# A change to a kernel

A Trainium2 kernel in raw Bass. Each change is traced through the code before it is run; then its result is given, and at the end why.

## The kernel

This version passes the check below. Parts that the changes do not touch are left out, as marked.

~~~python
from contextlib import ExitStack
import concourse.bass as bass
from concourse import mybir
F32 = mybir.dt.float32
F32R = mybir.dt.float32r
U32 = mybir.dt.uint32
I32 = mybir.dt.int32
BF16 = mybir.dt.bfloat16
ALU = mybir.AluOpType
ACT = mybir.ActivationFunctionType
AX_X = mybir.AxisListType.X
P = 128
EPS = 1e-5
L2_EPS = 1e-12
SCALE = 16.0
TOPK = 4
def build(nc, x, wq, wkv, wout, g_norm, g_out, wr_t, r_bias, aff_t, w1_t, b1, w2_t, b2, w_expert, w_shared, ident_in, tri_in, iota_in, out):
    B, N, D = x.shape
    HID = wq.shape[1]
    DH = P
    HEADS = HID // DH
    E = wr_t.shape[1]
    ND = w2_t.shape[1]
    F = P // 2
# ... lines 25 to 27 left out
    TOK = B * N
    TT = N // P
    KC = D // P
    TILES = TOK // P
    HP = HEADS // 2
    PAIR = 2 * N
    GT = 4
    NG = TILES // GT
    NB = TOK * TOPK // P + E
    SLOTS = NB * P
    DUOS = NB // 2
    assert TT == 2 and KC == 2 and HP == 8 and PAIR == 512
    x_rows = x.rearrange("b (t p) d -> p (b t) d", p=P)
    out_rows = out.rearrange("b (t p) d -> p (b t) d", p=P)
    slot_x = nc.dram_tensor("slot_x", (SLOTS, D), F32, kind="Internal").ap()
    slot_y = nc.dram_tensor("slot_y", (SLOTS, D), F32, kind="Internal").ap()
    block_expert = nc.dram_tensor("block_expert", (NB, 1), U32, kind="Internal").ap()
    with ExitStack() as whole:
        def sem(name):
            return whole.enter_context(nc.semaphore(name))
        def sbuf(ctx, name, shape, dt=F32):
            return ctx.enter_context(nc.sbuf_tensor(name, shape, dt))
        def psum(ctx, name, shape, dt=F32):
            return ctx.enter_context(nc.psum_tensor(name, shape, dt))
        def bcast(a, shape):
            return a.to_broadcast(shape)
        x_sb = sbuf(whole, "x_sb", [P, TILES, D])
        xn_t = sbuf(whole, "xn_t", [P, KC, TOK])
        attn_out = sbuf(whole, "attn_out", [P, TILES, D])
        ident = sbuf(whole, "ident", [P, P])
        slots = sbuf(whole, "slots", [P, TILES, TOPK], U32)
        gates = sbuf(whole, "gates", [P, TILES, TOPK])
        minus_half = sbuf(whole, "minus_half", [P, 8])
        spare = sbuf(whole, "spare", [P, 8])
        attention = ExitStack()
        xa_t = sbuf(attention, "xa_t", [P, KC, TOK])
        wq_hi = sbuf(attention, "wq_hi", [P, KC, HID], F32R)
        wq_lo = sbuf(attention, "wq_lo", [P, KC, HID], F32R)
        wkv_hi = sbuf(attention, "wkv_hi", [P, KC, 2 * DH], F32R)
        wkv_lo = sbuf(attention, "wkv_lo", [P, KC, 2 * DH], F32R)
        wo_hi = sbuf(attention, "wo_hi", [P, HEADS, D], F32R)
        wo_lo = sbuf(attention, "wo_lo", [P, HEADS, D], F32R)
        g_out_b = sbuf(attention, "g_out_b", [P, D])
# ... lines 71 to 79 stand in the diff
        b1_sb = sbuf(prep, "b1_sb", [P, 1])
        w2_sb = sbuf(prep, "w2_sb", [P, ND])
        b2_b = sbuf(prep, "b2_b", [P, ND])
# ... lines 83 to 92 stand in the diff
        task = sbuf(prep, "task", [P, B, ND])
        task_s = sbuf(prep, "task_s", [P, B])
        dom = sbuf(prep, "dom", [P, B, E])
        dom_part = sbuf(prep, "dom_part", [P, B, E])
        choice = sbuf(prep, "choice", [P, TILES, E])
# ... lines 98 to 104 stand in the diff
        tri_b = sbuf(prep, "tri_b", [P, P], BF16)
        ones_b = sbuf(prep, "ones_b", [P, P], BF16)
        count_i = sbuf(prep, "count_i", [P, E], I32)
        blocks_i = sbuf(prep, "blocks_i", [P, E], I32)
        blocks = sbuf(prep, "blocks", [P, E])
        ends = [sbuf(prep, f"ends{k}", [P, E]) for k in range(2)]
        slot_f = sbuf(prep, "slot_f", [P, TILES, TOPK])
        picked = sbuf(prep, "picked", [P, TILES, TOPK])
        row = sbuf(prep, "row", [P, 3, TILES])
        block_no = sbuf(prep, "block_no", [P, 1])
        owner = sbuf(prep, "owner", [P, 1])
        owner_i = sbuf(prep, "owner_i", [P, 1], U32)
# ... lines 117 to 126 stand in the diff
        ps_count = psum(prep_ps, "ps_count", [P, E])
        x_loaded = sem("x_loaded")
        const_loaded = sem("const_loaded")
        wq_loaded = sem("wq_loaded")
        wkv_loaded = sem("wkv_loaded")
        wo_loaded = sem("wo_loaded")
        half_set = sem("half_set")
        ln_step = sem("ln_step")
        var_ready = sem("var_ready")
        rstd_ready = sem("rstd_ready")
# ... lines 137 to 146 stand in the diff
        h1_ready = sem("h1_ready")
# ... lines 148 to 167 stand in the diff
                for b in range(B):
                    sp.dma_start(x_sb[:, b * TT:(b + 1) * TT, :], x_rows[:, b * TT:(b + 1) * TT, :]).then_inc(x_loaded, 16)
                sp.dma_start(wq_raw, wq.rearrange("(c p) n -> p c n", p=P)).then_inc(wq_loaded, 16)
# ... lines 171 to 176 stand in the diff
                sp.dma_start(block_expert, owner_i[:, :]).then_inc(owner_stored, 16)
                sp.wait_ge(owner_stored, 16)
                sp.wait_ge(slots_cleared, 16 * (SLOTS // (8 * P)))
            @block.scalar
            def _(act):
                def row_b(a, n):
                    return a.unsqueeze(0).to_broadcast([P, n])
                act.dma_start(ident[:, :], ident_in).then_inc(const_loaded, 16)
                act.dma_start(g_col[:, :], g_norm).then_inc(const_loaded, 16)
                act.dma_start(wr_sb[:, :, :], wr_t.rearrange("(c p) e -> p c e", p=P)).then_inc(const_loaded, 16)
                act.dma_start(w1_sb[:, :, :], w1_t.rearrange("(c p) e -> p c e", p=P)).then_inc(const_loaded, 16)
                act.dma_start(b1_sb[:, :], b1).then_inc(const_loaded, 16)
                act.dma_start(w2_sb[:, :], w2_t).then_inc(const_loaded, 16)
                act.dma_start(b2_b[:, :], row_b(b2, ND)).then_inc(const_loaded, 16)
                act.dma_start(rbias_b[:, :], row_b(r_bias, E)).then_inc(const_loaded, 16)
                act.dma_start(iota_b[:, :], row_b(iota_in[0:E], E)).then_inc(const_loaded, 16)
                act.dma_start(g_out_b[:, :], row_b(g_out, D)).then_inc(const_loaded, 16)
# ... lines 194 to 263 stand in the diff
                pe.wait_ge(h1_ready, 1)
# ... lines 265 to 272 stand in the diff
                    nc.tensor.matmul(ps_rank[:, tiles, :], ones_b[:, :], before_b[:, tiles, :], start=False, stop=True)
# ... lines 274 to 326 stand in the diff
                nc.vector.tensor_tensor(task[:, :, :], task[:, :, :], bcast(task_s[:, :].unsqueeze(2), [P, B, ND]), ALU.subtract).then_inc(task_max, 1)
                dve.wait_ge(task_exp, 1)
                then(nc.vector.tensor_reduce(task_s[:, :], task[:, :, :], AX_X, ALU.add))
                then(nc.vector.reciprocal(task_s[:, :], task_s[:, :]))
                then(nc.vector.scalar_tensor_tensor(task[:, :, :], task[:, :, :], 0.5, bcast(task_s[:, :].unsqueeze(2), [P, B, ND]), ALU.mult, ALU.mult))
                for a in range(ND):
                    dst = dom if a == 0 else dom_part
                    then(nc.vector.tensor_tensor(dst[:, :, :], bcast(task[:, :, a].unsqueeze(2), [P, B, E]),
# ... lines 335 to 375 stand in the diff
                then(nc.vector.tensor_copy(blocks[:, :], blocks_i[:, :]))
                then(nc.vector.tensor_copy(ends[0][:, :], blocks[:, :]))
                a, step = 0, 1
                while step < E:
                    nc.vector.tensor_copy(ends[1 - a][:, 0:step], ends[a][:, 0:step])
                    then(nc.vector.tensor_tensor(ends[1 - a][:, step:E], ends[a][:, step:E], ends[a][:, 0:E - step], ALU.add))
                    a, step = 1 - a, 2 * step
                last_end = ends[a]
                then(nc.vector.tensor_scalar(ends[1 - a][:, :], last_end[:, :], block_no[:, 0:1], None, ALU.is_le))
# ... lines 385 to 396 stand in the diff
        work = ExitStack()
        xs_hi = sbuf(work, "xs_hi", [P, KC, N], F32R)
        xs_lo = sbuf(work, "xs_lo", [P, KC, N], F32R)
        kv_rows = sbuf(work, "kv_rows", [P, TT, 2 * DH])
        k_sq = sbuf(work, "k_sq", [P, TT, DH])
        k_norm = sbuf(work, "k_norm", [P, TT, DH])
        kt_hi = sbuf(work, "kt_hi", [P, N], F32R)
        kt_lo = sbuf(work, "kt_lo", [P, N], F32R)
        v_hi = sbuf(work, "v_hi", [P, TT, DH], F32R)
        v_lo = sbuf(work, "v_lo", [P, TT, DH], F32R)
        QT = 2 * TT
        pick_f = sbuf(work, "pick_f", [P, QT, QT])
        pick_row = sbuf(work, "pick_row", [P, QT, QT], F32R)
        q_sq = sbuf(work, "q_sq", [P, 4, DH])
        q_sum = sbuf(work, "q_sum", [P, 4])
        q_var = sbuf(work, "q_var", [P, 4])
        q_scale = sbuf(work, "q_scale", [P, 4])
        k_sum = sbuf(work, "k_sum", [P, 2])
        k_var = sbuf(work, "k_var", [P, 2])
        k_scale = sbuf(work, "k_scale", [P, 2])
        q_norm = sbuf(work, "q_norm", [P, TT, 2, DH])
        qt_hi = sbuf(work, "qt_hi", [P, 2, PAIR], F32R)
        qt_lo = sbuf(work, "qt_lo", [P, 2, PAIR], F32R)
        w_f = sbuf(work, "w_f", [P, TT, PAIR])
        w_hi = sbuf(work, "w_hi", [P, 2, TT, PAIR], F32R)
        w_lo = sbuf(work, "w_lo", [P, 2, TT, PAIR], F32R)
# ... lines 423 to 430 left out
        row_stage = sbuf(work, "row_stage", [P, 2, D])
        slot_stage = sbuf(work, "slot_stage", [P, 2, TOPK], U32)
        work_ps = ExitStack()
        ps_q = psum(work_ps, "ps_q", [P, TT, 2, DH])
        ps_t = psum(work_ps, "ps_t", [P, PAIR])
        ps_s = psum(work_ps, "ps_s", [P, TT, PAIR])
        ps_av = psum(work_ps, "ps_av", [P, PAIR])
        ps_sum = psum(work_ps, "ps_sum", [P, 512])
        ps_acc = psum(work_ps, "ps_acc", [P, 2, TT, D])
# ... lines 440 to 507 left out
        with nc.Block() as block:
            @block.tensor
            def _(pe):
# ... lines 511 to 514 left out
                def step(b, hp):
# ... lines 516 to 593 left out
                    if live(b, hp, 3):
                        pe.wait_ge(sums_copied, u - 2)
                        nc.tensor.transpose(sum_turned, w_sums[:, :], ident[:, :]).then_inc(sums_turned, 1)
# ... lines 597 to 612 left out
            def _(act):
                def step(b, hp):
                    u = HP * b + hp
                    if hp == 0 and started(b):
# ... lines 617 to 619 left out
                        nc.scalar.activation(xs_hi[:, :, :], xa_t[:, :, cols], ACT.Copy).then_inc(xs_hi_ready, 1)
# ... lines 621 to 626 left out
                    if hp == 1 and started(b):
                        act.wait_ge(k_turned, b + 1)
                        nc.scalar.activation(kt_hi[:, :], ps_t[:, 0:N], ACT.Copy).then_inc(kt_hi_ready, 1)
                    if live(b, hp, 2):
# ... lines 631 to 633 left out
                        nc.scalar.activation(w_hi[:, hp % 2, :, :], w_f[:, :, :], ACT.Copy).then_inc(w_hi_ready, 1)
                    if live(b, hp, 3):
# ... lines 636 to 638 left out
                        nc.scalar.activation(ot_hi[:, (hp + 1) % 2, :], ps_av[:, :], ACT.Copy).then_inc(ot_hi_ready, 1)
                    if hp == 2 and started(b):
                        if not first(b):
                            act.wait_ge(av_done, HP * b)
                        nc.scalar.activation(v_hi[:, :, :], kv_rows[:, :, DH:2 * DH], ACT.Copy).then_inc(v_hi_ready, 1)
                    if live(b, hp, 3):
# ... lines 645 to 647 left out
                        nc.scalar.activation(w_sums[0:QT, :], sum_rows, ACT.Copy).then_inc(sums_copied, 1)
                    if live(b, hp, 1):
# ... lines 650 to 652 left out
                        nc.scalar.activation(qt_hi[:, (hp + 1) % 2, :], ps_t[:, :], ACT.Copy).then_inc(qt_hi_ready, 1)
                    if hp == 0 and started(b):
# ... lines 655 to 658 left out
                        nc.scalar.activation(kv_rows[:, :, :], ps_acc[:, 0, :, :], ACT.Copy).then_inc(kv_copied, 1)
# ... lines 660 to 668 left out
            def _(dve):
# ... lines 670 to 677 left out
                def batch_rows(b, t, count):
                    at = b * TT + t
                    return attn_out[:, at:at + count, :] if isinstance(at, int) else attn_out[:, bass.ds(at, count), :]
                def step(b, hp):
                    u = HP * b + hp
                    if hp == 0 and started(b):
                        dve.wait_ge(xs_hi_ready, b + 1)
                        cols = slice(b * N, (b + 1) * N) if isinstance(b, int) else bass.ds(b * N, N)
                        nc.vector.tensor_tensor(xs_lo[:, :, :], xa_t[:, :, cols], xs_hi[:, :, :].bitcast(F32), ALU.subtract).then_inc(xs_ready, 1)
# ... lines 687 to 693 left out
                    if hp == 5 and not first(b):
# ... lines 695 to 701 left out
                        nc.vector.tensor_tensor(rows, rows, bcast(g_out_b[:, :].unsqueeze(1), [P, TT, D]), ALU.mult).then_inc(out_normed, 1)
                    if hp == 1 and started(b):
                        dve.wait_ge(kt_hi_ready, b + 1)
                        nc.vector.tensor_tensor(kt_lo[:, :], ps_t[:, 0:N], kt_hi[:, :].bitcast(F32), ALU.subtract).then_inc(kt_lo_ready, 1)
                    if live(b, hp, 2):
                        dve.wait_ge(w_hi_ready, u - 1)
                        i = hp % 2
                        nc.vector.tensor_tensor(w_lo[:, i, :, :], w_f[:, :, :], w_hi[:, i, :, :].bitcast(F32), ALU.subtract).then_inc(w_lo_ready, 1)
                    if live(b, hp, 3):
                        i = (hp + 1) % 2
                        dve.wait_ge(ot_hi_ready, u - 2)
                        nc.vector.tensor_tensor(ot_lo[:, i, :], ps_av[:, :], ot_hi[:, i, :].bitcast(F32), ALU.subtract).then_inc(ot_lo_ready, 1)
                    if live(b, hp, 1):
                        i = (hp + 1) % 2
                        dve.wait_ge(qt_hi_ready, u)
                        nc.vector.tensor_tensor(qt_lo[:, i, :], ps_t[:, :], qt_hi[:, i, :].bitcast(F32), ALU.subtract).then_inc(qt_lo_ready, 1)
                    if hp == 0 and started(b):
                        dve.wait_ge(ksq_ready, b + 1)
                        nc.vector.tensor_reduce(k_sum[:, :], k_sq[:, :, :], AX_X, ALU.add).then_inc(k_link, 1)
                        dve.wait_ge(k_link, b + 1)
                        nc.vector.tensor_scalar(k_var[:, :], k_sum[:, :], 1.0 / SCALE, L2_EPS / SCALE, ALU.mult, ALU.add).then_inc(ksum_ready, 1)
                    if started(b):
                        dve.wait_ge(qsq_ready, u + 1)
                        nc.vector.tensor_reduce(q_sum[:, :], q_sq[:, :, :], AX_X, ALU.add).then_inc(q_link, 1)
# ... lines 726 to 738 left out
                    if live(b, hp, 4):
# ... lines 740 to 744 left out
                        for h in range(2):
                            for t in range(TT):
                                rows = batch_rows(of, t, 1).rearrange("p t d -> p (t d)")
                                scale = w_rec[:, hp % 2, h * TT + t:h * TT + t + 1]
# ... lines 749 to 781 left out
            def _(pool):
                def step(b, hp):
                    u = HP * b + hp
                    if hp == 0 and started(b):
                        pool.wait_ge(ksum_ready, b + 1)
                        nc.gpsimd.tensor_tensor(k_scale[:, :], k_var[:, :], minus_half[:, 0:2], ALU.pow).then_inc(kscale_ready, 1)
                    if hp == 2 and started(b):
                        pool.wait_ge(v_hi_ready, b + 1)
                        nc.gpsimd.tensor_tensor(v_lo[:, :, :], kv_rows[:, :, DH:2 * DH], v_hi[:, :, :].bitcast(F32), ALU.subtract).then_inc(v_ready, 1)
                    if started(b):
                        i, k = hp // SEND, hp % SEND
                        pool.wait_ge(rows_staged, 2 * b + i + 1)
                        pool.wait_ge(qsum_ready, u + 1)
                        nc.gpsimd.tensor_tensor(q_scale[:, :], q_var[:, :], minus_half[:, 0:4], ALU.pow).then_inc(qscale_ready, 1)
                        nc.gpsimd.indirect_dma_start(slot_x, bass.IndirectOffsetOnAxis(slot_stage[:, i, k:k + 1], 0), row_stage[:, i, :], None).then_inc(rows_sent[i], 16)
                    if hp == 4 and not first(b):
                        pool.wait_ge(ovar_ready, b)
                        nc.gpsimd.tensor_tensor(o_rstd[:, :], o_var[:, :], minus_half[:, 0:TT], ALU.pow).then_inc(orstd_ready, 1)
# ... lines 800 to 879 left out
        with nc.Block() as block:
            @block.sync
            def _(sp):
# ... lines 883 to 887 left out
                def step(d, i, j):
                    if on(d, 4):
                        sp.wait_ge(xe_turned, d - 3)
                    src = slots_of[d] if isinstance(d, int) else slots_of[bass.ds(d, 1)].rearrange("j p k d -> p (j k) d")
                    sp.dma_start(x_in[:, i, :, :], src).then_inc(xe_loaded[i], 16)
                    if on(d, 4):
                        sp.wait_ge(we_lo_ready, d - 3)
                    for k in range(2):
                        at = owners[0:1, 2 * d + k:2 * d + k + 1] if isinstance(d, int) else owners[0:1, bass.ds(2 * d + k, 1)]
                        e = sp.value_load(at, min_val=0, max_val=E - 1)
                        sp.dma_start(we_raw[:, i, k, :], w_expert[bass.ds(e, 1)].rearrange("e p n -> p (e n)")).then_inc(we_loaded[i], 16)
# ... lines 899 to 901 left out
            def _(pe):
# ... lines 903 to 938 left out
                def step(d, i, j):
# ... lines 940 to 949 left out
                    if on(d, 3):
# ... lines 951 to 955 left out
                        for k in range(2):
                            cols = slice(k * P, (k + 1) * P)
                            dst = ps_y[1 - n][:, k, :]
# ... lines 959 to 961 left out
                    if on(d, 1):
# ... lines 963 to 970 left out
                        for k in range(2):
                            cols = slice(k * P, (k + 1) * P)
                            dst = ps_gu[1 - n][:, cols]
# ... lines 974 to 983 left out
            def _(act):
# ... lines 985 to 993 left out
                def step(d, i, j):
                    n = i % 2
                    early = isinstance(j, int) and j == 0
                    if i == 0 and on(d, 0):
                        if not early:
                            act.wait_ge(su_done, j)
                        cols = slice(j * P, (j + 1) * P) if isinstance(j, int) else bass.ds(j * P, P)
                        nc.scalar.activation(xh[:, :, :], xn_t[:, :, cols], ACT.Copy).then_inc(xh_ready, 1)
                    if i == 1 and on(d, 0):
                        act.wait_ge(sg_done, j + 1)
                        if not early:
                            act.wait_ge(shid_ready, j)
                        nc.scalar.activation(gate_s[:, :], ps_sg[:, :], ACT.Silu).then_inc(sgate_ready, 1)
                    if i == 3 and on(d, 0):
                        act.wait_ge(shid_turned, j + 1)
                        if not early:
                            act.wait_ge(sy_done, j)
                        nc.scalar.activation(hs_hi[:, :, :].rearrange("p h t -> p (h t)"), ps_sg[:, :], ACT.Copy).then_inc(hs_hi_ready, 1)
                    if on(d, 2):
                        act.wait_ge(gu_done, d - 1)
                        if on(d, 4):
                            act.wait_ge(hid_ready, d - 3)
                        nc.scalar.activation(gate_e[F:P, n, :], ps_gu[n][0:F, 0:2 * P], ACT.Silu).then_inc(gate_ready, 1)
                    if on(d, 0):
                        act.wait_ge(xe_turned, d + 1)
                        nc.scalar.activation(xe_hi[:, n, :, :], ps_x[n][:, :, :], ACT.Copy).then_inc(xe_hi_ready, 1)
                    if on(d, 2):
                        act.wait_ge(hid_ready, d - 1)
                        if on(d, 4):
                            act.wait_ge(y_done, d - 3)
                        nc.scalar.activation(he[0:F, n, :], hid_e[:, n, :], ACT.Copy).then_inc(he_hi_ready, 1)
                    if on(d, -1):
                        split_weights(d + 1, (i + 1) % WBUF, j + (i + 1) // WBUF)
                    if on(d, 4):
                        act.wait_ge(y_copied, d - 3)
                        dst = slot_y.rearrange("(j k p) d -> j p k d", k=2, p=P)
                        dst = dst[d - 4] if isinstance(d, int) else dst[bass.ds(d - 4, 1)].rearrange("j p k d -> p (j k) d")
                        act.dma_start(dst, y_out[:, i, :, :]).then_inc(y_stored[i], 16)
# ... lines 1032 to 1035 left out
            def _(pool):
                def step(d, i, j):
                    pool.wait_ge(we_hi_ready, d + 1)
                    nc.gpsimd.tensor_tensor(we_lo[:, i, :, :], we_raw[:, i, :, :], we_hi[:, i, :, :].bitcast(F32), ALU.subtract).then_inc(we_lo_ready, 1)
                duos(pool, step, 0)
            @block.vector
            def _(dve):
                dve.wait_ge(sh_hi_ready, 1)
                nc.vector.tensor_tensor(sh_lo[:, :], sh_raw[:, :], sh_hi[:, :].bitcast(F32), ALU.subtract).then_inc(sh_lo_ready, 1)
                def step(d, i, j):
# ... lines 1046 to 1108 left out
        with nc.Block() as block:
# ... lines 1110 to 1136 left out
            def _(dve):
# ... lines 1138 to 1144 left out
                def body(g, i, first_g, last_g):
# ... lines 1146 to 1151 left out
                    for k in range(TOPK):
                        base = shared_y[:, tile_of(g, i), :].rearrange("p t d -> p (t d)") if k == 0 else total[:, i, :]
                        ins = nc.vector.scalar_tensor_tensor(total[:, i, :], picks[:, i, k, :], gate_now[:, i, k:k + 1], base, ALU.mult, ALU.add)
# ... lines 1155 to 1167 left out
def kernel(L0_attn_x, L0_attn_g_norm, L0_attn_Wq, L0_attn_Wkv, L0_attn_Wout, L0_attn_g_out, L0_ffn_Wr,
# ... lines 1169 to 1174 left out
    E, D, F = L0_ffn_Wg.shape
# ... lines 1176 to 1201 left out
~~~

## The check

Each version is built for the chip and then run in the instruction-level simulator with its race detector on. The run must end, and the outputs must be finite and agree with the reference within bounds. A version can fail by a data race, a semaphore race, a deadlock, NaN or inf, wrong values, a read of memory that it has not written, or a refusal by the build. The simulator fills memory that was never written with NaN and refuses most reads of bytes that still belong to an earlier tile.

## Change 1, to the kernel above

~~~diff
--- before.py
+++ after.py
@@ -71,9 +71,7 @@
         prep = ExitStack()
         wo_raw = sbuf(prep, "wo_raw", [P, HEADS, D])
         wkv_raw = sbuf(prep, "wkv_raw", [P, KC, 2 * DH])
-        xn = sbuf(prep, "xn", [P, TT, D])
-        xa = sbuf(prep, "xa", [P, TT, D])
-        xn_stat = sbuf(prep, "xn_stat", [P, KC, N])
+        xn_stat = sbuf(prep, "xn_stat", [P, 2, KC, N])
         g_col = sbuf(prep, "g_col", [P, KC])
         wr_sb = sbuf(prep, "wr_sb", [P, KC, E])
         w1_sb = sbuf(prep, "w1_sb", [P, KC, P])
@@ -83,10 +81,11 @@
         aff_b = sbuf(prep, "aff_b", [P, ND, E])
         rbias_b = sbuf(prep, "rbias_b", [P, E])
         iota_b = sbuf(prep, "iota_b", [P, E])
-        stats = sbuf(prep, "stats", [P, TT, 6])
-        meanvar = sbuf(prep, "meanvar", [P, TT, 2])
-        var_eps = sbuf(prep, "var_eps", [P, TT])
-        rstd = sbuf(prep, "rstd", [P, TT])
+        stats = sbuf(prep, "stats", [P, TILES, 6])
+        meanvar = sbuf(prep, "meanvar", [P, TILES, 2])
+        var_eps = sbuf(prep, "var_eps", [P, TILES])
+        rstd = sbuf(prep, "rstd", [P, TILES])
+        half_row = sbuf(prep, "half_row", [P, TILES])
         x_sum = sbuf(prep, "x_sum", [P, KC, B])
         raw_logits = sbuf(prep, "raw_logits", [P, TILES, E])
         h1_rep = sbuf(prep, "h1_rep", [P, B, P])
@@ -98,7 +97,8 @@
         top = sbuf(prep, "top", [P, TILES, 8])
         top_at = sbuf(prep, "top_at", [P, TILES, 8], U32)
         top_f = sbuf(prep, "top_f", [P, TILES, 8])
-        part = [sbuf(prep, f"part{k}", [P, TILES, E]) for k in range(2)]
+        parts = sbuf(prep, "parts", [P, TOPK, TILES, E])
+        part = [parts[:, k, :, :] for k in range(TOPK)]
         mask_b = sbuf(prep, "mask_b", [P, TILES, E], BF16)
         before_b = sbuf(prep, "before_b", [P, TILES + 1, E], BF16)
         tri_sb = sbuf(prep, "tri_sb", [P, P])
@@ -117,10 +117,11 @@
         zeros = sbuf(prep, "zeros", [P, D])
         wq_raw = attn_out[:, :, :].rearrange("p t d -> p (t d)").rearrange("p (c n) -> p c n", c=KC)
         hit = [attn_out[:, 4 * k:4 * k + 4, :].rearrange("p a (t e) -> p (a t) e", e=E) for k in range(TOPK)]
+        xa_rows = parts[:, :, :, :].rearrange("p k t e -> p (k t e)").rearrange("p (t d) -> p t d", d=D)
+        assert TOPK * E == D
         prep_ps = ExitStack()
-        ps_xn = psum(prep_ps, "ps_xn", [P, KC, N])
-        ps_xa = psum(prep_ps, "ps_xa", [P, KC, N])
-        ps_logits = psum(prep_ps, "ps_logits", [P, TT, E])
+        ps_xn = [psum(prep_ps, f"ps_xn{i}", [P, KC, N]) for i in range(2)]
+        ps_logits = psum(prep_ps, "ps_logits", [P, 2, TT, E])
         ps_h1 = psum(prep_ps, "ps_h1", [P, B])
         ps_task = psum(prep_ps, "ps_task", [P, B, ND])
         ps_rank = psum(prep_ps, "ps_rank", [P, TILES, E])
@@ -137,10 +138,11 @@
         xn_ready = sem("xn_ready")
         xa_ready = sem("xa_ready")
         xn_turned = sem("xn_turned")
+        xn_copied = sem("xn_copied")
+        xn_kept = sem("xn_kept")
         xa_turned = sem("xa_turned")
-        xn_copied = sem("xn_copied")
-        xn_summed = sem("xn_summed")
-        xa_copied = sem("xa_copied")
+        xa_kept = sem("xa_kept")
+        x_summed = sem("x_summed")
         logits_done = sem("logits_done")
         logits_copied = sem("logits_copied")
         h1_done = sem("h1_done")
@@ -148,20 +150,40 @@
         task_done = sem("task_done")
         task_max = sem("task_max")
         task_exp = sem("task_exp")
+        row_max = sem("row_max")
         choice_sub = sem("choice_sub")
         choice_exp = sem("choice_exp")
         zeros_set = sem("zeros_set")
         slots_cleared = sem("slots_cleared")
-        row_kept = sem("row_kept")
         tri_ready = sem("tri_ready")
+        hits_ready = sem("hits_ready")
         mask_ready = sem("mask_ready")
         ranked = sem("ranked")
+        score_parts = sem("score_parts")
+        scores_summed = sem("scores_summed")
+        places_ready = sem("places_ready")
+        place_parts = sem("place_parts")
         owner_ready = sem("owner_ready")
         owner_stored = sem("owner_stored")
         hi_split = sem("hi_split")
         lo_split = sem("lo_split")
-        LN_LINKS = 8
         CONSTS = 13
+        def batches(eng, step, late):
+            for b in range(4):
+                step(b, b % 2)
+            if eng is nc.tensor:
+                for b in range(4, B):
+                    step(b, b % 2)
+            else:
+                with eng.Fori(2, B // 2) as j:
+                    for i in range(2):
+                        step(2 * j + i, i)
+            for i in range(late):
+                step(B + i, i % 2)
+        def has(b, lag):
+            return not isinstance(b, int) or 0 <= b - lag < B
+        def of_batch(b, n):
+            return slice(b * n, (b + 1) * n) if isinstance(b, int) else bass.ds(b * n, n)
         with nc.Block() as block:
             @block.sync
             def _(sp):
@@ -171,6 +193,7 @@
                 sp.dma_start(wkv_raw[:, :, :], wkv.rearrange("(c p) n -> p c n", p=P)).then_inc(wkv_loaded, 16)
                 sp.dma_start(wo_raw[:, :, :], wout.rearrange("(h p) n -> p h n", p=P)).then_inc(wo_loaded, 16)
                 sp.wait_ge(zeros_set, 1)
+                sp.wait_ge(const_loaded, 16 * CONSTS)
                 for a in range(SLOTS // (8 * P)):
                     sp.dma_start(slot_x.rearrange("(a p r) d -> a p r d", p=P, r=8)[a], bcast(zeros[:, :].unsqueeze(1), [P, 8, D])).then_inc(slots_cleared, 16)
                 sp.wait_ge(owner_ready, 1)
@@ -194,70 +217,89 @@
                 act.dma_start(aff_b[:, :, :].rearrange("p a e -> p (a e)"), row_b(aff_t.rearrange("a e -> (a e)"), ND * E)).then_inc(const_loaded, 16)
                 act.dma_start(tri_sb[:, :], tri_in).then_inc(const_loaded, 16)
                 act.dma_start(block_no[:, :], iota_in.unsqueeze(1)).then_inc(const_loaded, 16)
-                act.wait_ge(const_loaded, 16 * CONSTS)
-                nc.scalar.activation(tri_b[:, :], tri_sb[:, :], ACT.Copy).then_inc(tri_ready, 1)
-                with act.Fori(0, B) as b:
-                    act.wait_ge(xn_ready, b + 1)
-                    nc.scalar.activation(x_sb[:, bass.ds(b * TT, TT), :], xn[:, :, :], ACT.Copy).then_inc(row_kept, 1)
-                    act.wait_ge(xn_turned, b + 1)
-                    nc.scalar.activation(xn_t[:, :, bass.ds(b * N, N)], ps_xn[:, :, :], ACT.Copy)
-                    act.wait_ge(logits_done, b + 1)
-                    act.wait_ge(xn_summed, b + 1)
-                    nc.scalar.activation(xn_stat[:, :, :], ps_xn[:, :, :], ACT.Copy).then_inc(xn_copied, 1)
-                    act.wait_ge(xa_turned, b + 1)
-                    for c in range(KC):
-                        last = nc.scalar.activation(xa_t[:, c, bass.ds(b * N, N)], ps_xa[:, c, :], ACT.Copy, scale=g_col[:, c:c + 1])
-                    last.then_inc(xa_copied, 1)
-                    act.wait_ge(logits_done, b + 2)
-                    nc.scalar.activation(raw_logits[:, bass.ds(b * TT, TT), :], ps_logits[:, :, :], ACT.Copy).then_inc(logits_copied, 1)
-                act.wait_ge(h1_done, 1)
-                nc.scalar.activation(h1_rep[:, :, :], bcast(ps_h1[:, :].unsqueeze(2), [P, B, P]), ACT.Gelu,
-                                     bias=b1_sb[:, 0:1], scale=1.0 / N).then_inc(h1_ready, 1)
                 act.wait_ge(wq_loaded, 16)
                 nc.scalar.activation(wq_hi[:, :, :], wq_raw, ACT.Copy).then_inc(hi_split, 1)
                 act.wait_ge(wkv_loaded, 16)
                 nc.scalar.activation(wkv_hi[:, :, :], wkv_raw[:, :, :], ACT.Copy).then_inc(hi_split, 1)
+                act.wait_ge(const_loaded, 16 * CONSTS)
+                nc.scalar.activation(tri_b[:, :], tri_sb[:, :], ACT.Copy).then_inc(tri_ready, 1)
+                def step(b, i):
+                    if has(b, 0):
+                        act.wait_ge(xn_turned, b + 1)
+                        if has(b, 2):
+                            act.wait_ge(logits_done, b - 1)
+                        nc.scalar.activation(xn_stat[:, i, :, :], ps_xn[i][:, :, :], ACT.Copy).then_inc(xn_copied, 1)
+                        nc.scalar.activation(xn_t[:, :, of_batch(b, N)], ps_xn[i][:, :, :], ACT.Copy).then_inc(xn_kept, 1)
+                    if has(b, 1):
+                        act.wait_ge(logits_done, b)
+                        nc.scalar.activation(raw_logits[:, of_batch(b - 1, TT), :], ps_logits[:, 1 - i, :, :], ACT.Copy).then_inc(logits_copied, 1)
+                batches(act, step, 1)
+                act.wait_ge(h1_done, 1)
+                nc.scalar.activation(h1_rep[:, :, :], bcast(ps_h1[:, :].unsqueeze(2), [P, B, P]), ACT.Gelu,
+                                     bias=b1_sb[:, 0:1], scale=1.0 / N).then_inc(h1_ready, 1)
                 act.wait_ge(wo_loaded, 16)
                 nc.scalar.activation(wo_hi[:, :, :], wo_raw[:, :, :], ACT.Copy).then_inc(hi_split, 1)
                 act.wait_ge(task_max, 1)
                 nc.scalar.activation(task[:, :, :], task[:, :, :], ACT.Exp).then_inc(task_exp, 1)
+                def turn_step(b, i):
+                    act.wait_ge(xa_turned, b + 1)
+                    for c in range(KC):
+                        last = nc.scalar.activation(xa_t[:, c, of_batch(b, N)], ps_xn[i][:, c, :], ACT.Copy, scale=g_col[:, c:c + 1])
+                    last.then_inc(xa_kept, 1)
+                batches(act, turn_step, 0)
                 act.wait_ge(choice_sub, 1)
                 nc.scalar.activation(raw_logits[:, :, :], raw_logits[:, :, :], ACT.Exp).then_inc(choice_exp, 1)
             @block.gpsimd
             def _(pool):
+                nc.gpsimd.memset(half_row[:, :], -0.5).then_inc(half_set, 1)
                 nc.gpsimd.memset(minus_half[:, :], -0.5).then_inc(half_set, 1)
                 nc.gpsimd.memset(zeros[:, :], 0.0).then_inc(zeros_set, 1)
-                pool.wait_ge(half_set, 1)
-                with pool.Fori(0, B) as b:
-                    for k in range(2):
-                        pool.wait_ge(var_ready, 2 * b + k + 1)
-                        nc.gpsimd.tensor_tensor(rstd[:, :], var_eps[:, :], minus_half[:, 0:TT], ALU.pow).then_inc(rstd_ready, 1)
+                pool.wait_ge(half_set, 2)
+                pool.wait_ge(var_ready, 1)
+                nc.gpsimd.tensor_tensor(rstd[:, :], var_eps[:, :], half_row[:, :], ALU.pow).then_inc(rstd_ready, 1)
+                pool.wait_ge(hi_split, 2)
+                nc.gpsimd.tensor_tensor(wkv_lo[:, :, :], wkv_raw[:, :, :], wkv_hi[:, :, :].bitcast(F32), ALU.subtract).then_inc(lo_split, 1)
+                nc.gpsimd.tensor_tensor(wq_lo[:, 0, :], wq_raw[:, 0, :], wq_hi[:, 0, :].bitcast(F32), ALU.subtract).then_inc(lo_split, 1)
+                pool.wait_ge(var_ready, 2)
+                nc.gpsimd.tensor_tensor(rstd[:, :], var_eps[:, :], half_row[:, :], ALU.pow).then_inc(rstd_ready, 1)
+                nc.gpsimd.tensor_tensor(wq_lo[:, 1, :], wq_raw[:, 1, :], wq_hi[:, 1, :].bitcast(F32), ALU.subtract).then_inc(lo_split, 1)
+                pool.wait_ge(row_max, 1)
+                nc.gpsimd.tensor_tensor(raw_logits[:, :, :], raw_logits[:, :, :], bcast(row[:, 0, :].unsqueeze(2), [P, TILES, E]), ALU.subtract).then_inc(choice_sub, 1)
                 pool.wait_ge(hi_split, 3)
                 nc.gpsimd.tensor_tensor(wo_lo[:, :, :], wo_raw[:, :, :], wo_hi[:, :, :].bitcast(F32), ALU.subtract).then_inc(lo_split, 1)
+                pool.wait_ge(hits_ready, 1)
+                pool.wait_ge(mask_ready, 1)
+                pool.wait_ge(choice_exp, 1)
+                for k in range(TOPK):
+                    nc.gpsimd.tensor_tensor(part[k], hit[k], raw_logits[:, :, :], ALU.mult).then_inc(score_parts, 1)
+                pool.wait_ge(places_ready, 1)
+                pool.wait_ge(scores_summed, 1)
+                nc.gpsimd.tensor_tensor(part[3], hit[3], choice[:, :, :], ALU.mult).then_inc(place_parts, 1)
             @block.tensor
             def _(pe):
+                def step(b, i):
+                    if has(b, 0):
+                        pe.wait_ge(xn_ready, b + 1)
+                        if has(b, 2):
+                            pe.wait_ge(xn_kept, b - 1)
+                        for c in range(KC):
+                            for t in range(TT):
+                                at = b * TT + t
+                                src = x_sb[:, at, c * P:(c + 1) * P]
+                                last = nc.tensor.transpose(ps_xn[i][:, c, t * P:(t + 1) * P], src, ident[:, :])
+                        last.then_inc(xn_turned, 1)
+                    if has(b, 1):
+                        pe.wait_ge(xn_copied, b)
+                        if has(b, 3):
+                            pe.wait_ge(logits_copied, b - 2)
+                        for t in range(TT):
+                            for c in range(KC):
+                                last = nc.tensor.matmul(ps_logits[:, 1 - i, t, :], xn_stat[:, 1 - i, c, t * P:(t + 1) * P], wr_sb[:, c, :],
+                                                        start=(c == 0), stop=(c == KC - 1))
+                        last.then_inc(logits_done, 1)
                 pe.wait_ge(const_loaded, 16 * CONSTS)
-                with pe.Fori(0, B) as b:
-                    pe.wait_ge(xn_ready, b + 1)
-                    pe.wait_ge(xn_copied, b + 1)
-                    for c in range(KC):
-                        for t in range(TT):
-                            last = nc.tensor.transpose(ps_xn[:, c, t * P:(t + 1) * P], xn[:, t, c * P:(c + 1) * P], ident[:, :])
-                    last.then_inc(xn_turned, 1)
-                    pe.wait_ge(xa_ready, b + 1)
-                    pe.wait_ge(xa_copied, b + 1)
-                    for c in range(KC):
-                        for t in range(TT):
-                            last = nc.tensor.transpose(ps_xa[:, c, t * P:(t + 1) * P], xa[:, t, c * P:(c + 1) * P], ident[:, :])
-                    last.then_inc(xa_turned, 1)
-                    pe.wait_ge(xn_copied, b + 2)
-                    pe.wait_ge(logits_copied, b + 1)
-                    for t in range(TT):
-                        for c in range(KC):
-                            last = nc.tensor.matmul(ps_logits[:, t, :], xn_stat[:, c, t * P:(t + 1) * P], wr_sb[:, c, :],
-                                                    start=(c == 0), stop=(c == KC - 1))
-                    last.then_inc(logits_done, 1)
-                pe.wait_ge(xn_summed, B + 1)
+                batches(nc.tensor, step, 1)
+                pe.wait_ge(x_summed, B // 2)
                 for c in range(KC):
                     last = nc.tensor.matmul(ps_h1[:, :], w1_sb[:, c, :], x_sum[:, c, :], start=(c == 0), stop=(c == KC - 1))
                 last.then_inc(h1_done, 1)
@@ -265,8 +307,21 @@
                 for b in range(B):
                     last = nc.tensor.matmul(ps_task[:, b, :], h1_rep[:, b, :], w2_sb[:, :], start=True, stop=True)
                 last.then_inc(task_done, 1)
+                def turn_step(b, i):
+                    pe.wait_ge(xa_ready, b + 1)
+                    if has(b, 2):
+                        pe.wait_ge(xa_kept, b - 1)
+                    else:
+                        pe.wait_ge(xn_kept, B)
+                    for c in range(KC):
+                        for t in range(TT):
+                            at = b * TT + t
+                            src = xa_rows[:, at, c * P:(c + 1) * P]
+                            last = nc.tensor.transpose(ps_xn[i][:, c, t * P:(t + 1) * P], src, ident[:, :])
+                    last.then_inc(xa_turned, 1)
+                batches(nc.tensor, turn_step, 0)
                 pe.wait_ge(tri_ready, 2)
-                pe.wait_ge(mask_ready, 1)
+                pe.wait_ge(mask_ready, 2)
                 for h in range(2):
                     tiles = slice(h * TILES // 2, (h + 1) * TILES // 2)
                     nc.tensor.matmul(ps_rank[:, tiles, :], tri_b[:, :], mask_b[:, tiles, :], start=True, stop=False)
@@ -274,53 +329,32 @@
                 nc.tensor.matmul(ps_count[:, :], ones_b[:, :], before_b[:, TILES, :], start=True, stop=True).then_inc(ranked, 1)
             @block.vector
             def _(dve):
-                for k, s in enumerate((xn_summed, xn_copied, xa_copied, logits_done, logits_copied)):
-                    nc.vector.memset(spare[:, k:k + 1], 0.0).then_inc(s, 1)
+                chain = [0]
+                def then(ins):
+                    chain[0] += 1
+                    ins.then_inc(ln_step, 1)
+                    dve.wait_ge(ln_step, chain[0])
                 nc.vector.memset(ones_b[:, :], 1.0).then_inc(tri_ready, 1)
                 nc.vector.memset(before_b[:, 0, :], 0.0)
                 dve.wait_ge(x_loaded, 16 * B)
-                with dve.Fori(0, B) as b:
-                    links = [0]
-                    def link(ins):
-                        links[0] += 1
-                        ins.then_inc(ln_step, 1)
-                        dve.wait_ge(ln_step, b * LN_LINKS + links[0])
-                    for k, (dst, ready) in enumerate(((xn, xn_ready), (xa, xa_ready))):
-                        for t in range(TT):
-                            src = x_sb[:, bass.ds(b * TT + t, 1), :].rearrange("p a d -> p (a d)") if k == 0 else xn[:, t, :]
-                            last = nc.vector.bn_stats(stats[:, t, :], src)
-                        link(last)
-                        nc.vector.memset(spare[:, 7:8], 0.0)
-                        for t in range(TT):
-                            last = nc.vector.bn_aggr(meanvar[:, t, :], stats[:, t, :])
-                        link(last)
-                        nc.vector.tensor_scalar(var_eps[:, :], meanvar[:, :, 1], EPS, None, ALU.add).then_inc(var_ready, 1)
-                        dve.wait_ge(rstd_ready, 2 * b + k + 1)
-                        for t in range(TT):
-                            src = x_sb[:, bass.ds(b * TT + t, 1), :].rearrange("p a d -> p (a d)") if k == 0 else xn[:, t, :]
-                            last = nc.vector.tensor_scalar(dst[:, t, :], src, meanvar[:, t, 0:1], rstd[:, t:t + 1], ALU.subtract, ALU.mult)
-                            if t == 0:
-                                link(last)
-                        last.then_inc(ready, 1)
-                        dve.wait_ge(ready, b + 1)
-                        if k == 0:
-                            dve.wait_ge(xn_copied, b + 2)
-                            red = nc.vector.tensor_reduce(x_sum[:, :, bass.ds(b, 1)].rearrange("p c o -> p (c o)"), xn_stat[:, :, :], AX_X, ALU.add)
-                            red.then_inc(xn_summed, 1)
-                            link(nc.vector.memset(spare[:, 5:6], 0.0))
-                    dve.wait_ge(xa_turned, b + 1)
-                    dve.wait_ge(row_kept, b + 1)
-                    link(nc.vector.memset(spare[:, 6:7], 0.0))
-                    assert links[0] == LN_LINKS, links
-                chain = [0]
-                route_step = sem("route_step")
-                def then(ins):
-                    chain[0] += 1
-                    ins.then_inc(route_step, 1)
-                    dve.wait_ge(route_step, chain[0])
-                dve.wait_ge(hi_split, 2)
-                then(nc.vector.tensor_tensor(wq_lo[:, :, :], wq_raw, wq_hi[:, :, :].bitcast(F32), ALU.subtract))
-                nc.vector.tensor_tensor(wkv_lo[:, :, :], wkv_raw[:, :, :], wkv_hi[:, :, :].bitcast(F32), ALU.subtract)
+                for k, (dst, ready) in enumerate(((x_sb, xn_ready), (xa_rows, xa_ready))):
+                    for t in range(TILES):
+                        last = nc.vector.bn_stats(stats[:, t, :], x_sb[:, t, :])
+                    then(last)
+                    for t in range(TILES):
+                        last = nc.vector.bn_aggr(meanvar[:, t, :], stats[:, t, :])
+                    then(last)
+                    nc.vector.tensor_scalar(var_eps[:, :], meanvar[:, :, 1], EPS, None, ALU.add).then_inc(var_ready, 1)
+                    dve.wait_ge(rstd_ready, k + 1)
+                    for t in range(TILES):
+                        last = nc.vector.tensor_scalar(dst[:, t, :], x_sb[:, t, :], meanvar[:, t, 0:1], rstd[:, t:t + 1], ALU.subtract, ALU.mult)
+                        if t % TT == TT - 1:
+                            last.then_inc(ready, 1)
+                    dve.wait_ge(ready, B)
+                for q in range(B // 2):
+                    dve.wait_ge(xn_kept, 2 * q + 2)
+                    nc.vector.tensor_reduce(x_sum[:, :, 2 * q:2 * q + 2], xn_t[:, :, 2 * q * N:(2 * q + 2) * N].rearrange("p c (b n) -> p c b n", b=2),
+                                            AX_X, ALU.add).then_inc(x_summed, 1)
                 dve.wait_ge(task_done, 1)
                 then(nc.vector.tensor_tensor(task[:, :, :], ps_task[:, :, :], bcast(b2_b[:, :].unsqueeze(1), [P, B, ND]), ALU.add))
                 then(nc.vector.tensor_reduce(task_s[:, :], task[:, :, :], AX_X, ALU.max))
@@ -335,41 +369,37 @@
                                                  bcast(aff_b[:, a, :].unsqueeze(1), [P, B, E]), ALU.mult))
                     if a:
                         then(nc.vector.tensor_tensor(dom[:, :, :], dom[:, :, :], dom_part[:, :, :], ALU.add))
-                dve.wait_ge(logits_copied, B + 1)
+                dve.wait_ge(logits_copied, B)
                 logits4 = raw_logits[:, :, :].rearrange("p (b t) e -> p b t e", t=TT)
                 for t in range(TT):
-                    then(nc.vector.tensor_tensor(logits4[:, :, t, :], logits4[:, :, t, :], dom[:, :, :], ALU.add))
+                    last = nc.vector.tensor_tensor(logits4[:, :, t, :], logits4[:, :, t, :], dom[:, :, :], ALU.add)
+                then(last)
                 then(nc.vector.tensor_tensor(choice[:, :, :], raw_logits[:, :, :], bcast(rbias_b[:, :].unsqueeze(1), [P, TILES, E]), ALU.add))
-                then(nc.vector.tensor_reduce(row[:, 0, :], raw_logits[:, :, :], AX_X, ALU.max))
-                nc.vector.tensor_tensor(raw_logits[:, :, :], raw_logits[:, :, :], bcast(row[:, 0, :].unsqueeze(2), [P, TILES, E]), ALU.subtract).then_inc(choice_sub, 1)
+                nc.vector.tensor_reduce(row[:, 0, :], raw_logits[:, :, :], AX_X, ALU.max).then_inc(row_max, 1)
                 for t in range(TILES):
-                    then(nc.vector.max(top[:, t, :], choice[:, t, :]))
+                    last = nc.vector.max(top[:, t, :], choice[:, t, :])
+                then(last)
+                for t in range(TILES):
                     last = nc.vector.max_index(top_at[:, t, :], top[:, t, :], choice[:, t, :])
                 then(last)
                 then(nc.vector.tensor_copy(top_f[:, :, :], top_at[:, :, :]))
+                dve.wait_ge(lo_split, 3)
                 for k in range(TOPK):
                     last = nc.vector.tensor_tensor(hit[k], bcast(iota_b[:, :].unsqueeze(1), [P, TILES, E]),
                                                    bcast(top_f[:, :, k].unsqueeze(2), [P, TILES, E]), ALU.is_equal)
+                last.then_inc(hits_ready, 1)
+                dve.wait_ge(hits_ready, 1)
+                dve.wait_ge(xa_turned, B)
+                for k in range(2):
+                    last = nc.vector.tensor_tensor(part[k], hit[2 * k], hit[2 * k + 1], ALU.add)
                 then(last)
-                for k in range(2):
-                    last = nc.vector.tensor_tensor(part[k][:, :, :], hit[2 * k], hit[2 * k + 1], ALU.add)
-                then(last)
-                then(nc.vector.tensor_tensor(mask_b[:, :, :], part[0][:, :, :], part[1][:, :, :], ALU.add))
+                nc.vector.tensor_tensor(mask_b[:, :, :], part[0], part[1], ALU.add).then_inc(mask_ready, 1)
+                dve.wait_ge(mask_ready, 1)
                 for t in range(TILES):
                     last = nc.vector.tensor_tensor(before_b[:, t + 1, :], before_b[:, t, :], mask_b[:, t, :], ALU.add)
                     if t < TILES - 1:
                         then(last)
                 last.then_inc(mask_ready, 1)
-                dve.wait_ge(choice_exp, 1)
-                then(nc.vector.tensor_reduce(row[:, 1, :], raw_logits[:, :, :], AX_X, ALU.add))
-                for k in range(TOPK):
-                    then(nc.vector.tensor_tensor(part[k % 2][:, :, :], hit[k], raw_logits[:, :, :], ALU.mult))
-                    last = nc.vector.tensor_reduce(picked[:, :, k], part[k % 2][:, :, :], AX_X, ALU.add)
-                then(last)
-                then(nc.vector.tensor_reduce(row[:, 0, :], picked[:, :, :], AX_X, ALU.add))
-                then(nc.vector.scalar_tensor_tensor(row[:, 2, :], row[:, 1, :], 1e-8, row[:, 0, :], ALU.mult, ALU.add))
-                then(nc.vector.reciprocal(row[:, 1, :], row[:, 2, :]))
-                nc.vector.tensor_tensor(gates[:, :, :], picked[:, :, :], bcast(row[:, 1, :].unsqueeze(2), [P, TILES, TOPK]), ALU.mult)
                 dve.wait_ge(ranked, 1)
                 then(nc.vector.tensor_scalar(count_i[:, :], ps_count[:, :], float(P - 1), None, ALU.add))
                 then(nc.vector.tensor_scalar(blocks_i[:, :], count_i[:, :], 7, None, ALU.arith_shift_right))
@@ -385,12 +415,27 @@
                 then(nc.vector.tensor_reduce(owner[:, :], ends[1 - a][:, :], AX_X, ALU.add))
                 nc.vector.tensor_scalar(owner_i[:, :], owner[:, :], float(E - 1), None, ALU.min).then_inc(owner_ready, 1)
                 then(nc.vector.tensor_tensor(blocks[:, :], last_end[:, :], blocks[:, :], ALU.subtract))
-                then(nc.vector.scalar_tensor_tensor(choice[:, :, :], bcast(blocks[:, :].unsqueeze(1), [P, TILES, E]), float(P),
-                                                    ps_rank[:, :, :], ALU.mult, ALU.add))
+                nc.vector.scalar_tensor_tensor(choice[:, :, :], bcast(blocks[:, :].unsqueeze(1), [P, TILES, E]), float(P),
+                                               ps_rank[:, :, :], ALU.mult, ALU.add).then_inc(places_ready, 1)
+                dve.wait_ge(choice_exp, 1)
+                nc.vector.tensor_reduce(row[:, 1, :], raw_logits[:, :, :], AX_X, ALU.add)
                 for k in range(TOPK):
-                    then(nc.vector.tensor_tensor(part[k % 2][:, :, :], hit[k], choice[:, :, :], ALU.mult))
-                    last = nc.vector.tensor_reduce(slot_f[:, :, k], part[k % 2][:, :, :], AX_X, ALU.add)
+                    dve.wait_ge(score_parts, k + 1)
+                    last = nc.vector.tensor_reduce(picked[:, :, k], part[k], AX_X, ALU.add)
+                last.then_inc(scores_summed, 1)
+                dve.wait_ge(scores_summed, 1)
+                dve.wait_ge(places_ready, 1)
+                for k in range(TOPK - 1):
+                    last = nc.vector.tensor_tensor(part[k], hit[k], choice[:, :, :], ALU.mult)
                 then(last)
+                for k in range(TOPK - 1):
+                    last = nc.vector.tensor_reduce(slot_f[:, :, k], part[k], AX_X, ALU.add)
+                then(nc.vector.tensor_reduce(row[:, 0, :], picked[:, :, :], AX_X, ALU.add))
+                then(nc.vector.scalar_tensor_tensor(row[:, 2, :], row[:, 1, :], 1e-8, row[:, 0, :], ALU.mult, ALU.add))
+                then(nc.vector.reciprocal(row[:, 1, :], row[:, 2, :]))
+                nc.vector.tensor_tensor(gates[:, :, :], picked[:, :, :], bcast(row[:, 1, :].unsqueeze(2), [P, TILES, TOPK]), ALU.mult)
+                dve.wait_ge(place_parts, 1)
+                then(nc.vector.tensor_reduce(slot_f[:, :, TOPK - 1], part[TOPK - 1], AX_X, ALU.add))
                 nc.vector.tensor_copy(slots[:, :, :], slot_f[:, :, :])
         prep_ps.close()
         prep.close()
~~~

### Trace

1. Hunks in order.
- H1: `xn`, `xa` go; `xn_stat` becomes `[P, 2, KC, N]`.
- H2: `stats`, `meanvar`, `var_eps`, `rstd` grow to TILES; `half_row` is new.
- H3: `parts [P, TOPK, TILES, E]`, four views `part[k]`.
- H4: `xa_rows` aliases `parts`; `ps_xn` is two tensors; `ps_xa` goes; `ps_logits` becomes `[P, 2, TT, E]`.
- H5, H6: new semaphores; helpers `batches`, `has`, `of_batch`.
- H7: SP waits `const_loaded` before clearing `slot_x`.
- H8: ACT, Pool and PE bodies are rewritten with double buffers.
- H9: PE `turn_step`; `mask_ready` target 2.
- H10: DVE norms over all tiles, the first in place; priming memsets and `route_step` go.
- H11, H12: routing is split between DVE and Pool.

2. Sizes. D = 256, N = 256, HID = 2048, E = 64 by the new assert. `wq_raw` covers `attn_out`: TILES × 256 = 2 × 2048, so TILES = 16, B = 8. `hit[k]` is 4 × 256 = 16 × 64 elements, which agrees. `xa_rows` is 4096 elements = 16 × 256.

3. Space. `parts` adds 8 KiB, `xn_stat` 2 KiB, `xn` and `xa` free 4 KiB: about 6.6 KiB net. The large tensors listed come to 64 + 16 + 32 + 4 + 16 + 8 + 2 + 16 KiB plus about 30 KiB of smaller ones, near 190 KiB; the shapes depending on ND are not printed, so no exact total. PSUM still has seven tensors, each `ps_xn[i]` 2 KiB; `ps_logits` is 2 × 2 × 64 × 4 = 1024 bytes, both halves inside one 2 KiB bank unless the allocator places it across a boundary, which the printed lines do not show.

4. Counts without priming. PE step b waits `xn_ready >= b+1`; DVE increments at t = 1, 3, …, 15, eight times. `xn_kept >= b-1` at b = 2 is 1: batch 0's second copy, last reader of `ps_xn[0]`. ACT b = 2 waits `logits_done >= 1` before overwriting `xn_stat[:, 0]`, read by logits 0. At b = 8, ACT waits `logits_done >= 8` and copies batch 7; DVE waits `logits_copied >= 8`. `Fori(2, 4)` gives b = 4..7. `x_summed` reaches 4 = B // 2. All targets are reachable.

5. Deadlock? ACT first waits `wq_loaded`, `wkv_loaded`, both DMAs without conditions. Pool: rstd 1 needs `var_ready` 1; `hi_split >= 2` comes from ACT's first two copies; rstd 2 needs `var_ready` 2, after DVE got `rstd_ready` 1. PE step b needs ACT step b−1 (`xn_copied >= b`), which needs `xn_turned >= b` and `logits_done >= b-2`, both earlier on PE. ACT `turn_step` follows `task_exp`, and PE `turn_step` follows `task_done`; DVE's `xa_turned >= 8` wait comes after `task_exp`. `choice_exp` needs `choice_sub`, which needs `row_max`, issued before DVE waits on Pool. No cycle appears.

6. Do the two halves of `ps_logits` collide? PE step b, second part, writes `ps_logits[:, 1 - i, t, :]` for batch b−1 after `logits_copied >= b - 2`, which covers the copy of batch b−3 only. ACT step b−1, second part, copies batch b−2 from the other half after `logits_done >= b-1`.
- b = 2: PE writes half 1 (batch 1), bytes 512..1023, with no `logits_copied` wait; it waits `xn_copied >= 2`, ACT step 1's first instruction. ACT step 1 then issues the `xn_t` copy and the read of half 0 (batch 0), bytes 0..511. PE waits only for the first of the three, so its matmuls run beside that read.
- b = 5: PE writes half 0 (batch 4) after `logits_copied >= 3` (batches 0..2) and `xn_copied >= 5`; ACT step 4 reads half 1 (batch 3) after that increment. Unordered again.
- b = 8: PE writes half 1 (batch 7) against ACT's read of batch 6 in half 0.
The bytes are disjoint, but all 128 partitions and one bank are shared. The Trainium skill, "PSUM — Partial Sum Buffer", states that two engines on one bank and quadrant at once collide even at disjoint columns, and that guarding goes by bank, not address. The old code waited `logits_copied >= b + 1` (primed by one) before every write, which covered the previous copy. That guard is gone: a TensorE write against a ScalarE read in one bank.

7. Accumulation bits. Each group runs c = 0, 1 back to back; the next `start` clears bits, not data, so finished halves stay readable. Values are unaffected by this alone.

8. `ps_xn` reuse. `turn_step` b = 0, 1 waits `xn_kept >= 8`; later `xa_kept >= b-1`. ACT reads `ps_xn[i]` while PE writes `ps_xn[1-i]`, a separate full 2 KiB tensor. `xa_kept` sits on the last of two ACT copies; ordering of the c = 0 copy rests on the strict FIFO queue of ScalarE. That is the weaker point, but it closes.

9. In-place norm. `tensor_scalar(x_sb[:, t], x_sb[:, t])` overlaps exactly; pass k = 1 reads `x_sb` after `dve.wait_ge(ready, B)`. `stats`, `meanvar` are chained by `then`. `var_eps` is rewritten after `rstd_ready` 1; Pool rewrites `rstd` after `var_ready` 2, after the `xn_ready >= 8` wait. `half_set >= 2` covers `half_row`. `x_sum` now reads `xn_t` after `xn_kept >= 2q+2`, the same values as before.

10. Aliases. `hit` overwrites `wq_raw` after `lo_split >= 3`: the three increments are Pool's wkv, wq0, wq1, with `wo_lo` fourth in Pool order and itself gated after `row_max`. DVE could meet 3 only with both wq halves or with `wo_lo`, which follows them on each Q7 core. A detector might question this, since `wo_lo` is not ordered with that wait; it is later than step 6. `part[0..1]` overwrite `xa_rows` after `xa_turned >= 8`. Pool's `part[k]` writes wait `mask_ready >= 1`, after `mask_b` read them.

11. Routing tail. Pool subtracts in `raw_logits` after `row_max`; the `choice` read finished by `then`. `row[:, 0]` is rewritten after `choice_exp`. DVE rewrites `part[0..2]` after `scores_summed`; Pool writes `part[3]` after `places_ready` and `scores_summed`. `choice` is overwritten long after `max_index`. The `row[:, 1]` reduce is followed by several self-waits before use. `mask_ready >= 1` on DVE precedes the second increment; Pool's wait may be met later, harmlessly. The final copy of `slot_f` follows `then` links after the first three reduces.

12. Weighing. Counts, aliases and values hold. The earliest fault is step 6: from PE step 2 onward the logits matmul into one half of `ps_logits` is unordered with the ACT read of the other half in the same bank. It precedes the doubt on `lo_split`. The forecast is a PSUM bank conflict reported as a data race; a pass would need the halves to sit in different banks or the detector to judge by bytes.

Verdict before the run: it fails with a data race (chance of passing: 22 in 100).

### Result

The version failed with a data race.

~~~text
PsumBankConflict: PSUM bank conflict (core 0): Activation READ(ps_logits) and the earlier PE WRITE(ps_logits) both use PSUM bank 2, partitions 0-31, and nothing orders them: the earlier instruction is PE instruction #20 and engine Activation is only synchronized with PE instructions through #12.
Prior Instruction I-302 :  PE Matmult out=[dt.float32@ps_logits_set+192:[[256, 128], [1, 64]]] in=[dt.float32@wr_sb_set+64:[[128, 128], [1, 64]], dt.float32@xn_stat_set+896:[[1024, 128], [1, 128]]] start_tensor_calc=False stop_tensor_calc=True tile_size=(128, 128) tile_position=(0, 0)  update:S[logits_done]++1
Current Instruction I-113 : ACT Activation wait:S[logits_done]>=1 out=[dt.float32@raw_logits_set:[[1024, 128], [1, 128]]] in=[dt.float32@ps_logits_set:[[256, 128], [1, 128]], 0, 1, 0] func=ActivationFunctionType.Copy  update:S[logits_copied]++1
~~~

## Trying a fix

Step 6, its b = 2 case: I-302 is PE #20, batch 1's last logits matmul (`ps_logits_set+192`, half 1); I-113 is ACT's copy of batch 0, ordered only through #12. The repair here makes PE await that copy, so the `logits_copied` guard moves one batch later.

~~~diff
--- before.py
+++ after.py
@@ -291,6 +291,6 @@
                     if has(b, 1):
                         pe.wait_ge(xn_copied, b)
-                        if has(b, 3):
-                            pe.wait_ge(logits_copied, b - 2)
+                        if has(b, 2):
+                            pe.wait_ge(logits_copied, b - 1)
                         for t in range(TT):
                             for c in range(KC):
~~~

PE step b now writes batch b-1 only after ACT has copied batches 0 to b-2, so no read shares the bank with a write. ACT's copy of batch b-2 needs `logits_done` b-1, signalled by PE step b-1, so no cycle forms; at b = 8 the target 7 is reachable. No space changes. The remaining risk is a second fault in the routing tail or the `lo_split` count, hidden until now. Chance of passing: 84 in 100.

The patched version passed the check.

The patched version passed, though not on a chip. It confirms that ordering PE's write after the last `ps_logits` read suffices, and the check found no second fault. The fault is cured: the one bank is never written and read unordered. Given up is the overlap of one batch's logits matmuls with the preceding batch's copy. Halves in separate banks would keep it, but apart from bank 2 in the message the bank layout is not printed.

## Why change 1 failed

The deciding rule is in the Trainium skill, "PSUM — Partial Sum Buffer": two engines on one bank and quadrant at once collide even at disjoint columns, so guarding goes by bank. Before the change, PE's `logits_copied` wait on a primed semaphore covered every earlier copy. By that page an overlap on a chip raises `PSUM_COLLISION` and corrupts reads (not run).

The trace in hindsight. Step 6 decided it, and the message settles step 3's doubt about placement: the two halves share a bank.

Step 3's sum of large tensors, 158 KiB, is low. With HEADS = 16, `wo_hi`, `wo_lo` and `wo_raw` take 16 KiB each, so the large tensors come to 64 + 32 + 4 + 48 + 2 + 16 = 166 KiB. The smaller ones come to about 36 KiB, not the step's 30 KiB, so the total is about 202 KiB, not "near 190 KiB"; an exact total still needs the unprinted ND.

Step 5 says that `row_max` is issued "before DVE waits on Pool". DVE's two `rstd_ready` waits come earlier, but Pool makes both of those increments before it waits for `row_max`, so no cycle follows.

Step 10 doubts `wo_lo` because it is "not ordered with that wait". For a wait for at least a count, an uncounted increment is also safe when it is ordered after the counted ones. `wo_lo` is Pool's fourth increment, after the three that `lo_split >= 3` counts, so there is no race. The patched version left those lines alone and passed.

To carry over. When a change double-buffers a matmul output as two halves of one PSUM tensor and loosens the wait so that one half is written while the other is read, compute the bytes per partition and find where the tensor starts in its bank. Halves inside one 2 KiB bank on the same quadrants still collide when nothing orders the write and the read; they need separate banks, separate quadrants or something that orders the two, such as a wait that covers the latest read.
